# A change to a kernel

A Trainium2 kernel in raw Bass. Each change is traced through the code before it is run; then its result is given, and at the end why.

## The inputs

The reference program's inputs, by name, type and shape:

~~~text
L0_attn_x: float32 [1, 2048, 128]
L0_attn_Wq: float32 [128, 128]
L0_attn_Wk: float32 [128, 128]
L0_attn_Wv: float32 [128, 128]
L0_attn_Wo: float32 [128, 128]
L0_attn_gamma: float32 [128]
L0_attn_beta: float32 [128]
L0_ffn_ln1_w: float32 [128]
L0_ffn_ln2_w: float32 [128]
L0_ffn_Wq: float32 [128, 128]
L0_ffn_bq: float32 [128]
L0_ffn_Wk: float32 [128, 32]
L0_ffn_bk: float32 [32]
L0_ffn_Wv: float32 [128, 32]
L0_ffn_bv: float32 [32]
L0_ffn_qn_w: float32 [8]
L0_ffn_kn_w: float32 [8]
L0_ffn_Wg: float32 [8, 8]
L0_ffn_bg: float32 [8]
L0_ffn_Wo: float32 [128, 128]
L0_ffn_bo: float32 [128]
L0_ffn_Wr: float32 [128, 8]
L0_ffn_br: float32 [8]
L0_ffn_W1: float32 [8, 128, 512]
L0_ffn_b1: float32 [8, 512]
L0_ffn_W2: float32 [8, 256, 128]
L0_ffn_b2: float32 [8, 128]
~~~

## The kernel

This version passes the check below. Parts that the changes do not touch are left out, as marked.

~~~python
import numpy as np
from contextlib import ExitStack
import concourse.bass as bass
from concourse import mybir
F32 = mybir.dt.float32
BF16 = mybir.dt.bfloat16
I32 = mybir.dt.int32
U32 = mybir.dt.uint32
ALU = mybir.AluOpType
ACT = mybir.ActivationFunctionType
AX = mybir.AxisListType.X
P = 128
S = 2048
T = S // P
NH, HD = 16, 8
NKV = 4
HG = 4
NA = NH // HG
NG = 2 * NA
CH = 512
NC = S // CH
BPC = CH // P
NE, HID = 8, 256
# ... lines 24 to 32 left out
NT = S // P + NE - 1
ROW = P + 1
YRING = 4
LAG = 2
RING = 8
NBUF = 3
STAGED = 4
SLOT_GROUP = [0, 1, 4, 2, 5, 3, 6, 7]
SLOT_OF = [SLOT_GROUP.index(NA + a) for a in range(NA)]
# ... lines 42 to 45 left out
STEPS = [s for c in range(NC) for s in chunk_steps(c)]
NS = len(STEPS)
N = NS * NG
FIRST = [min(s for s in range(NS) if STEPS[s][0] == c) for c in range(NC)]
LAST = [max(s for s in range(NS) if STEPS[s][0] == c) for c in range(NC)]
DIAGONAL = [s for s in range(NS) if STEPS[s][1][0][0] >= BPC * STEPS[s][0]]
SEQ = [(slot, s) for c in range(NC) for slot in range(2) for s in range(FIRST[c], LAST[c] + 1)]
SEQ += [(slot, s) for slot in range(2, NG) for s in range(NS)]
INDEX = {step: n for n, step in enumerate(SEQ)}
CHUNKS = [(slot, STEPS[s][0]) for slot, s in SEQ if s in LAST]
CHUNK_NO = {chunk: k for k, chunk in enumerate(CHUNKS)}
def at(slot, s):
    return INDEX[slot, s]
def width(s):
    return sum(CH - q0 for kb, q0, col in STEPS[s][1])
def masked(n):
    return 2 * sum(len(STEPS[s][1]) for slot, s in SEQ[:n + 1] if s in DIAGONAL)
def ended(n):
# ... lines 64 to 69 stand in the diff
def item_width(i):
    qb, kc = ITEMS[i]
    return (qb % BPC + 1) * P if kc == qb // BPC else CH
def spread_maxima():
    out = [[] for _ in range(N)]
    for a, (first, end) in enumerate(MAX_SPAN):
        total = sum(width(SEQ[n][1]) + 400 for n in range(first, end))
        work = HG * sum(item_width(i) + 64 for i in range(len(ITEMS)))
# ... lines 78 to 83 stand in the diff
                u += 1
    return out
MAXIMA = spread_maxima()
def unit_number(unit):
    a, item, hh = unit
    return UNITS * a + HG * item + hh
def maxima_at(n):
    u = MAXIMA[n] if n < N else []
# ... lines 92 to 94 left out
def maxima_end(a, c):
    return max(n for n in range(N) for u in MAXIMA[n] if u[0] == a and ITEMS[u[1]][0] // BPC == c)
# ... lines 97 to 101 left out
    FRONT_AT[18 + 4 * c] = [("AV", c)]
PROLOGUE = [("X", 0), ("P", 0), ("P", 1), ("Q", 0), ("K", 0), ("X", 1), ("P", 2), ("P", 3), ("X", 2)]
VALUES_AT = {max(at(slot - 2, NS - 1), at(slot - 1, 0)) + 4: slot for slot in range(2, NG)}
SHIFT_AT = {}
# ... lines 106 to 125 stand in the diff
for j in range(NT + 2):
# ... lines 127 to 134 stand in the diff
    out = []
    ring = [4, 5, 7, 0, 1, 2, 3, 6]
    for i, w in enumerate(PROLOGUE):
        out.append((w, ring[i % 8], "A" if w[0] == "X" else "D"))
    free = 0
    for n in range(END):
        if n == 0:
            for bank in (0, 1, 2, 3):
                out.append((("scores", bank), bank, None))
        if n == LAG:
            out.append((("values", 0), 6, None))
        parts = maxima_at(n)
        for u in (*parts[0], *parts[1]):
            out.append((("unit", unit_number(u)), 4 + unit_number(u) % 2, "M"))
        if ended(n - LAG - 1) is not None:
            out.append((("turn", ended(n - LAG - 1)), 7, "D"))
        for u in parts[2]:
            out.append((("unit", unit_number(u)), 4 + unit_number(u) % 2, "M"))
        for name, k in works(n):
            if name == "M":
                if k < NT:
                    out.append((("up", k), 4, "D"))
                if 1 <= k <= NT:
                    out.append((("ut", k - 1), 5, "A"))
                if k >= 2:
                    out.append((("y", k - 2), 7, "D"))
            elif (name, k) in [w for ws in FRONT_AT.values() for w in ws]:
                out.append(((name, k), (4, 5, 7)[free % 3], "A" if name in ("X", "AV") else "D"))
                free += 1
            else:
                out.append(((name, k), 7, "A" if name in ("O", "G", "H", "E", "L") else "D"))
# ... lines 166 to 170 left out
READ = {r: {key: i for i, key in enumerate([k for k, b, x in USES if x == r])} for r in ("A", "D")}
def before_use():
    out, last = {}, {}
    for key, bank, reader in USES:
        out[key] = last.get(bank)
        last[bank] = key
# ... lines 177 to 181 left out
L_WA, L_WO, L_WG, L_BO, L_WR, L_BR = 0, 512, 640, 768, 896, 904
# ... lines 183 to 185 left out
def build(nc, x, front, late, const, W1, W2, b1, b2, out):
    with ExitStack() as ctx:
        def sb(name, shape, dt=F32):
            return ctx.enter_context(nc.sbuf_tensor(name, shape, dt))
        def sem(name):
            return ctx.enter_context(nc.semaphore(name))
        XN = sb("XN", [P, T, P])
        QA = sb("QA", [P, NBUF, NC, HG, CH], BF16)
        KA = sb("KA", [P, NBUF, NC, HG, CH], BF16)
        PR = sb("PR", [P, RING, 2, CH])
# ... lines 196 to 198 left out
        AOF = sb("AOF", [P, T, ROW])
# ... lines 200 to 203 left out
        LAT = sb("LAT", [P, NL])
# ... lines 205 to 217 left out
        HS = sb("HS", [P, 3, BPC * 20])
# ... lines 219 to 226 left out
        CNT = sb("CNT", [P, 4, NE])
        POSF = sb("POSF", [P, T])
        POS = sb("POS", [P, T], U32)
        EIDF = sb("EIDF", [P, NT])
        EID = sb("EID", [P, NT], I32)
        YIF = sb("YIF", [P, NT])
# ... lines 233 to 239 left out
        SPARE = CON[:, K_SPARE:K_SPARE + NT]
        TILE = CON[:, K_TILE:K_TILE + NT]
# ... lines 242 to 244 left out
        WA = LAT[:, L_WA:L_WA + 4 * P].rearrange("p (a n) -> p a n", a=4)
# ... lines 246 to 248 left out
        def flat(stack, b, dt=F32):
            f = stack[:, b, :, :, :].rearrange("p c h s -> p (c h s)")
            return f.bitcast(F32) if dt is F32 else f
        q2, k2 = flat(QA, 2), flat(KA, 2)
        RT = q2[:, 0:640].rearrange("p (t h d) -> p t h d", t=BPC, h=NH + NKV)
        HSQ = q2[:, 640:1280].rearrange("p (t h d) -> p t h d", t=BPC, h=NH + NKV)
        TMP = q2[:, 1280:1920].rearrange("p (a t h d) -> p a t h d", a=2, t=BPC, h=NH + NKV)
# ... lines 256 to 259 left out
        SP3 = [flat(s, 2, BF16)[:, half + i * PARTS * CH:half + (i + 1) * PARTS * CH]
               .rearrange("p (i n) -> p i n", i=PARTS) for s in (QA, KA) for i in range(2)]
        KS3 = flat(QA, 2, BF16)[:, half + 2 * PARTS * CH:half + 2 * PARTS * CH + 2 * PARTS * P]\
# ... lines 263 to 269 left out
        H2T = AOF
# ... lines 271 to 273 left out
        EQ = vf[:, P:P + NT * NE].rearrange("p (j e) -> p j e", j=NT)
        LG = vx[:, 0:4 * T * NE].rearrange("p (a t e) -> p a t e", a=4, t=T)
        TE = vx[0:PARTS * NE, 4 * T * NE:4 * T * NE + NT * P // 2].bitcast(BF16).rearrange("p (j n) -> p j n", j=NT)
        W1S = flat(QA, 2).rearrange("p (e n) -> p e n", e=NE)
        W2S = flat(KA, 2)[:, 0:2048].rearrange("p (e m n) -> p e m n", e=NE, m=2)
        XG = flat(KA, 2)[:, 2048:2048 + 3 * CH].rearrange("p (a n) -> p a n", a=3)
        XS = flat(QA, 0)[:, 0:NT * ROW].rearrange("p (t n) -> p t n", t=NT)
        k0 = flat(KA, 0)
        LNO = k0[:, 0:2 * CH].rearrange("p (a t n) -> p a t n", a=2, t=BPC)
        LNT = k0[:, 1024:1024 + S]
        SG = FC[:, 0, :].rearrange("p (a n) -> p a n", a=2)
        UA = FC[:, 1, :].rearrange("p (a n) -> p a n", a=2)
# ... lines 286 to 296 stand in the diff
        KPF = [nc.dram_tensor(f"k_shared_{c}", [PARTS, NKV, HD, CH], BF16, kind="Internal").ap() for c in range(NC)]
        XGD = nc.dram_tensor("expert_tokens", [NT * P, ROW], F32, kind="Internal").ap()
        YD = nc.dram_tensor("expert_outputs", [S + NT * P, P], F32, kind="Internal").ap()
        s_x = [sem(f"x_loaded_{c}") for c in range(NC)]
# ... lines 301 to 303 left out
        s_v = sem("vector_chain")
# ... lines 305 to 335 left out
        s_ex = sem("probabilities_ready")
# ... lines 337 to 339 left out
        s_pv = sem("value_products_done")
# ... lines 341 to 351 left out
        s_zd = sem("expert_tokens_zeroed")
# ... lines 353 to 357 left out
        s_h2 = sem("ffn_tile_normed")
        s_oh = sem("onehot_ready")
        s_cb = sem("tile_counts_ready")
        s_pos = sem("places_ready")
        s_eid = sem("tile_experts_ready")
        s_mv = sem("tokens_moved")
        s_xs = sem("expert_tokens_loaded")
# ... lines 365 to 367 left out
        s_y = [sem(f"expert_output_stored_{a}") for a in range(YRING)]
        s_yl = [sem(f"expert_outputs_loaded_{c}") for c in range(NC)]
        s_xr = sem("x_reloaded")
        s_v4 = sem("first_variances_ready")
        s_d4 = sem("first_deviations_inverted")
        s_ln = sem("ln_operand_ready")
        s_lt = sem("layernorm_turned")
# ... lines 375 to 380 stand in the diff
            engine.wait_ge(s_fl, FILL[key] + 1)
        def read(engine, key):
            sems = {"A": s_ra, "D": s_rd}
            engine.wait_ge(sems[READER[key]], READ[READER[key]][key] + 1)
# ... lines 385 to 392 left out
        def _(sp):
            xv = x[0].rearrange("(t p) n -> p t n", p=P)
            sp.dma_start(XN[:, 0:4, :], xv[:, 0:4, :]).then_inc(s_x[0], 16)
            sp.dma_start(CON[:, :], const).then_inc(s_kc, 16)
            for c in range(1, NC):
                sp.dma_start(XN[:, 4 * c:4 * c + 4, :], xv[:, 4 * c:4 * c + 4, :]).then_inc(s_x[c], 16)
# ... lines 399 to 402 left out
            def constant_shift(b):
                for i in range(2):
                    sp.dma_start(QA[STACK + i:STACK + i + 1, b, :, :, :].rearrange("p c h (t s) -> p (c h t) s", s=P),
# ... lines 406 to 413 left out
            def load(slot, c):
                b, g = slot % NBUF, SLOT_GROUP[slot]
                for j in range(PARTS):
                    sp.dma_start(QA[r * j:r * (j + 1), b, c, :, :].rearrange("p h s -> p (h s)"),
                                 QP[c][j, g].rearrange("d h s -> d (h s)").unsqueeze(1)
                                 .broadcast_to([HD, PARTS, HG * CH])).then_inc(s_st[b][c], 16)
                for j in range(PARTS):
                    if g < NKV:
# ... lines 422 to 434 left out
            def store_first(c, isk):
                m = NC + 2 * c + isk
                sp.wait_ge(s_lo, 2 * NC + 2 * c + isk + 1)
                dst = KPA[c][:, 0:NA] if isk else QP[c][:, NA:NG]
# ... lines 439 to 459 left out
            def shift(k):
                a, c = k // NC, k % NC
                b, n = SLOT_OF[a] % NBUF, HG * BPC
                read(sp, ("T", k))
                for i in range(2):
                    sp.dma_start(QA[STACK + i:STACK + i + 1, b, c, :, :].rearrange("p h (t s) -> p (h t) s", s=P),
                                 MROW[i * n:(i + 1) * n, k % 2, :]).then_inc(s_sh[b][c], 16)
            def event(name, k):
                if name == "load":
                    sp.wait_ge(s_sc, 2 * (at(k - NBUF, NS - 1) + 1))
                    for c in range(NC):
                        load(k, c)
                    if k == FFN_SLOT:
# ... lines 473 to 475 left out
                if name == "biases":
# ... lines 477 to 480 left out
                    sp.dma_start(XGD.rearrange("(j p) n -> p j n", p=P),
                                 ZERO[:, :].unsqueeze(1).broadcast_to([P, NT, ROW])).then_inc(s_zd, 16)
                if name == "experts":
                    sp.wait_ge(s_sc, 2 * at(FFN_SLOT + 1, 0))
                    sp.dma_start(W1S, W1).then_inc(s_moe, 16)
                    sp.dma_start(W2S, W2).then_inc(s_moe, 16)
                if name == "tokens":
# ... lines 488 to 508 stand in the diff
                sp.dma_start(ov[:, 4 * c:4 * c + 4, :], RS[:, 4 * c:4 * c + 4, :]).then_inc(s_out, 16)
            sp.wait_ge(s_out, 16 * NC)
        @block.gpsimd
        def _(gp):
            n_links = [0]
            def link(ins):
                n_links[0] += 1
                ins.then_inc(s_g, 1)
                gp.wait_ge(s_g, n_links[0])
            gp.memset(MHALF[:, :], -0.5).then_inc(s_half, 1)
            gp.memset(ONEB[:, :], 1.0).then_inc(s_1b, 1)
            for b in range(2):
                link(gp.memset(VA[:, b, :, :, :].rearrange("p t h n -> p (t h) n"), 0.0))
                gp.memset(VA[:, b, :, :, HD:HD + 1].rearrange("p t h n -> p (t h) n"), 1.0).then_inc(s_vz, 1)
            gp.wait_ge(s_half, 1)
            gp.wait_ge(s_vz, 2)
            def power(out_, in_, n, ready, number, done):
                gp.wait_ge(ready, number)
                gp.tensor_tensor(out_, in_, MHALF[:, 0:n], ALU.pow).then_inc(done, 1)
            def tiles(c):
                return slice(BPC * c, BPC * (c + 1))
            def rstd(c):
                power(ST[:, 1, tiles(c)], ST[:, 0, tiles(c)], BPC, s_var, c + 1, s_rstd)
            def rms(c):
                power(ST[:, 3, tiles(c)], ST[:, 2, tiles(c)], BPC, s_ms, c + 1, s_rms)
            def rope_second(c):
                qk = QKV[:, c % 2, :, 0:160].rearrange("p t (h d) -> p t h d", d=HD)
                r2, tmp = RT[:, :, :, H2:HD], TMP[:, 1, :, :, :]
                cos = FRC[:, F_COS:F_COS + T * H2].rearrange("p (t n) -> p t n", t=T)[:, tiles(c), :]
                sin = FRC[:, F_SIN:F_SIN + T * H2].rearrange("p (t n) -> p t n", t=T)[:, tiles(c), :]
                shape = [P, BPC, NH + NKV, H2]
                read(gp, ("P", 2 * c + 1))
                if c >= 1:
                    gp.wait_ge(s_qk, c)
                link(gp.tensor_tensor(r2, qk[:, :, :, 0:H2], sin.unsqueeze(2).broadcast_to(shape), ALU.mult))
                link(gp.tensor_tensor(tmp, qk[:, :, :, H2:HD], cos.unsqueeze(2).broadcast_to(shape), ALU.mult))
                gp.tensor_tensor(r2, r2, tmp, ALU.add).then_inc(s_r2, 1)
            def keep_values(c):
                v = QKV[:, c % 2, :, 160:192]
                for b in range(2):
                    gp.tensor_copy(VA[:, b, tiles(c), :, 0:HD],
                                   v[:, :, b * HD:(b + 1) * HD].unsqueeze(2).broadcast_to([P, BPC, HG, HD]))\
                      .then_inc(s_va, 1)
                gp.tensor_copy(VF[:, tiles(c), :], v).then_inc(s_vf, 1)
            def build_values(slot):
                g = SLOT_GROUP[slot]
                gp.wait_ge(s_pv, at(slot - 2, NS - 1) + 1)
                dst = VA[:, slot % 2, :, :, 0:HD]
                if g < NKV:
                    gp.wait_ge(s_vf, NC)
                    src = VF[:, :, g * HD:(g + 1) * HD].unsqueeze(2).broadcast_to([P, T, HG, HD])
                else:
                    read(gp, ("AV", NC - 1))
                    src = VXA[:, :, (g - NA) * 32:(g - NA + 1) * 32].rearrange("p t (h d) -> p t h d", h=HG)
                gp.tensor_copy(dst, src).then_inc(s_va, 1)
            def masks(n):
                s = SEQ[n][1]
                for p in range(2):
                    gp.wait_ge(s_ex, 2 * n + p + 1)
                    for kb, q0, col0 in STEPS[s][1]:
                        v = PR[:, (2 * n + p) % RING, :, col0:col0 + P]
                        gp.affine_select(out=v, in_=v, compare_op=ALU.is_ge, fill=0.0, base=0,
# ... lines 571 to 581 left out
            keep_values(1)
            def biased(c):
                filled(gp, ("X", NC - 1))
                gp.wait_ge(s_lc, 16)
# ... lines 586 to 592 stand in the diff
                if n == 1:
                    rope_second(2)
                    rms(3)
                    keep_values(2)
# ... lines 597 to 599 left out
                if n == 20:
                    link(gp.memset(ZERO[:, :], 0.0))
                    gp.sem_inc(s_zz, 1)
                if n in VALUES_AT:
                    build_values(VALUES_AT[n])
                if n in (30, 32, 34, 36):
                    biased((30, 32, 34, 36).index(n))
                for o, ws in FFN_AT.items():
# ... lines 608 to 621 stand in the diff
                for w, j in MOE_AT.get(n, ()):
                    if w == "M" and j >= 2:
                        i = j - 2
                        if i == 0:
                            gp.wait_ge(s_yi, 1)
                        read(gp, ("y", i))
                        gp.indirect_dma_start(YD, bass.IndirectOffsetOnAxis(YI[:, i:i + 1], 0), YS[:, i % YRING, :], None)\
                          .then_inc(s_y[i % YRING], 16)
        @block.scalar
        def _(act):
            act.dma_start(FRC[:, :], front).then_inc(s_fc, 16)
            def turned(c):
                filled(act, ("X", c))
                act.activation(XTF[:, c * CH:(c + 1) * CH], PS[:, BANK["X", c], :], ACT.Copy).then_inc(s_ra, 1)
            def squares(c):
                read(act, ("P", 2 * c + 1))
# ... lines 638 to 641 left out
            def first_part(n):
                key, dst, factor = source(n)
                filled(act, key)
# ... lines 645 to 652 left out
                act.activation(dst[:, 0, :], PS[:, BANK[key], 0:w], ACT.Copy, scale=factor).then_inc(s_hi, 1)
# ... lines 654 to 663 left out
            def values_first(c):
                filled(act, ("AV", c))
                act.wait_ge(s_lo, 2 * NC)
                act.activation(VXA[:, BPC * c:BPC * (c + 1), :].rearrange("p t (g d) -> p t g d", d=HD),
                               PS[:, BANK["AV", c], :].rearrange("p (t d g) -> p t g d", t=BPC, d=HD), ACT.Copy)\
                   .then_inc(s_ra, 1)
            def work(name, k):
                key = (name, k)
                bank = PS[:, BANK[key], :] if key in BANK else None
# ... lines 673 to 686 left out
                if name == "O":
                    filled(act, key)
                    if k >= 1:
                        filled(act, ("W", k - 1))
                    act.activation(O1T, bank, ACT.Copy).then_inc(s_ra, 1)
                if name == "G":
                    filled(act, key)
                    if k >= 1:
                        act.wait_ge(s_gt, k)
                    act.activation(GE, bank, ACT.Tanh, bias=HBG, scale=0.5).then_inc(s_ra, 1)
                if name == "W":
                    read(act, key)
                    if k >= 1:
                        act.wait_ge(s_m2, k)
                    act.activation(SQX, XN[:, BPC * k:BPC * (k + 1), :].rearrange("p t n -> p (t n)"), ACT.Square)\
                       .then_inc(s_q2, 1)
                if name == "H":
                    filled(act, key)
                    if k >= 1:
                        filled(act, ("R", k - 1))
                    act.activation(XTC, bank, ACT.Copy, scale=col(C_LN2)).then_inc(s_ra, 1)
                if name == "E":
                    filled(act, key)
                    if k >= 3:
                        filled(act, ("up", BPC * (k - 2) - 1))
                    w = P * min(BPC, NT - BPC * k)
                    act.activation(XG[:, k % 3, 0:w], bank[:, 0:w], ACT.Copy, scale=col(C_LN2)).then_inc(s_ra, 1)
                if name == "L":
                    filled(act, key)
                    act.activation(LNT[:, k * CH:(k + 1) * CH], bank, ACT.Identity, bias=HBETA, scale=HGAMMA)\
                       .then_inc(s_ra, 1)
                if name == "M":
                    if k < NT:
                        filled(act, ("up", k))
                        if k >= 2:
                            read(act, ("up", k - 2))
                        act.activation(SG[:, k % 2, :], PS[:, 4, HID:2 * HID], ACT.Tanh, scale=0.5).then_inc(s_us, 1)
                    if 1 <= k <= NT:
                        i = k - 1
                        filled(act, ("ut", i))
                        if i >= 2:
                            filled(act, ("y", i - 2))
                        act.activation(UT[:, i % 2, :], PS[:, 5, 0:2 * P], ACT.Copy, scale=0.5).then_inc(s_ra, 1)
            for n in range(END):
                for p in range(2):
                    if n < N:
                        if n >= RING // 2:
                            act.wait_ge(s_pv, n - RING // 2 + 1)
                        act.wait_ge(s_sc, 2 * n + p + 1)
                        if n == 0 and p == 0:
                            act.wait_ge(s_const, 1)
# ... lines 738 to 748 stand in the diff
                before = BEFORE_USE[key]
                if before is None:
                    return
                if before[0] == "unit":
                    pe.wait_ge(s_mr, before[1] + 1)
                elif READER[before] in ("A", "D"):
                    read(pe, before)
            def turn_xn(c):
                pe.wait_ge(s_xn, c + 1)
                for i in range(BPC):
                    last = pe.transpose(PS[:, BANK["X", c], i * P:(i + 1) * P], XN[:, BPC * c + i, :], ID)
                last.then_inc(s_fl, 1)
            def project(k):
                c = k // 2
                read(pe, ("X", c))
                pe.wait_ge(s_wn, 1)
                for i in range(2):
                    t = 2 * k + i
                    last = pe.matmul(PS[:, BANK["P", k], i * 192:(i + 1) * 192], XTF[:, t * P:(t + 1) * P], WN[:, :],
                                     start=True, stop=True)
                last.then_inc(s_fl, 1)
            def turn_q(c):
                pe.wait_ge(s_qk, c + 1)
                for i in range(BPC):
                    last = pe.transpose(PS[:, BANK["Q", c], i * P:(i + 1) * P],
                                        RQ[:, i, :], ID)
                last.then_inc(s_fl, 1)
            def turn_k(c):
                pe.transpose(PS[:, BANK["K", c], 0:P],
                             RK, ID).then_inc(s_fl, 1)
            def max_unit(unit):
# ... lines 780 to 785 left out
                bank = PS[:, 4 + u % 2, :]
# ... lines 787 to 789 left out
                for r in range(0, P, STRIP):
                    q = qb % BPC * P + r
                    last = pe.matmul(bank[r:r + STRIP, 0:w], QA[0:STACK, b, c, hh, q:q + STRIP],
# ... lines 793 to 801 left out
            def scores(n, p):
# ... lines 803 to 808 left out
                else:
                    pe.wait_ge(s_ex, 2 * (n - 1) + p + 1)
                if p == 0 and s == FIRST[c]:
                    loaded(slot, c)
                    pe.wait_ge(s_one, 16 * (2 if slot < 2 else 3))
                    if ffn:
                        pe.wait_ge(s_cs, 32 * (2 if slot < FFN_SLOT else 3))
# ... lines 816 to 827 left out
            def values(n):
# ... lines 829 to 837 left out
                pe.wait_ge(s_ex, 2 * n + 2)
# ... lines 839 to 845 left out
                last.then_inc(s_pv, 1)
# ... lines 847 to 852 left out
            experts = []
            def expert(j):
                if j < NT:
                    if j == 0:
                        pe.wait_ge(s_eid, 1)
# ... lines 858 to 885 left out
            def work(name, k):
# ... lines 887 to 905 left out
                if name == "AV":
                    for i in range(BPC):
                        t = BPC * k + i
                        last = pe.matmul(bank[:, i * P:(i + 1) * P], XTF[:, t * P:(t + 1) * P], WA[:, 2, :],
# ... lines 910 to 915 left out
                if name == "O":
                    read(pe, ("turn", CHUNK_NO[FFN_SLOT, k]))
                    for i in range(BPC):
                        last = pe.transpose(bank[:, i * P:(i + 1) * P], AOF[:, BPC * k + i, 0:P], ID)
                    last.then_inc(s_fl, 1)
                if name == "G":
                    read(pe, ("O", k))
                    pe.matmul(bank, LAT[:, L_WG:L_WG + P], O1T, start=True, stop=True).then_inc(s_fl, 1)
                if name == "W":
# ... lines 925 to 930 left out
                if name == "H":
                    pe.wait_ge(s_h2, k + 1)
                    for i in range(BPC):
                        last = pe.transpose(bank[:, i * P:(i + 1) * P], H2T[:, BPC * k + i, 0:P], ID)
                    last.then_inc(s_fl, 1)
                if name == "R":
                    read(pe, ("H", k))
# ... lines 938 to 941 left out
                if name == "N":
# ... lines 943 to 945 left out
                if name == "B":
# ... lines 947 to 950 left out
                if name == "E":
                    pe.wait_ge(s_xs, 16)
                    for i in range(min(BPC, NT - BPC * k)):
                        last = pe.transpose(bank[:, i * P:(i + 1) * P], XS[:, BPC * k + i, 0:P], ID)
                    last.then_inc(s_fl, 1)
                if name == "L":
                    pe.wait_ge(s_ln, k + 1)
# ... lines 958 to 963 stand in the diff
                work(name, k)
            for n in range(END):
                parts = maxima_at(n)
                for p in range(2):
                    if n < N:
# ... lines 969 to 971 left out
                if 0 <= n - LAG < N:
                    values(n - LAG)
                if ended(n - LAG - 1) is not None:
                    turn(ended(n - LAG - 1))
                for unit in parts[2]:
# ... lines 977 to 990 stand in the diff
            def link(ins):
                n_links[0] += 1
                ins.then_inc(s_v, 1)
                dve.wait_ge(s_v, n_links[0])
            def tiles(c):
                return slice(BPC * c, BPC * (c + 1))
# ... lines 997 to 1003 left out
            def statistics(c):
                dve.wait_ge(s_x[c], 16)
                moments(lambda t: XN[:, t, :], c)
                dve.tensor_scalar(ST[:, 0, tiles(c)], MV[:, tiles(c), 1], 1e-5, None, ALU.add).then_inc(s_var, 1)
            def normed(c):
                dve.wait_ge(s_rstd, c + 1)
                for t in range(BPC * c, BPC * (c + 1)):
                    last = dve.tensor_scalar(XN[:, t, :], XN[:, t, :], MV[:, t, 0:1], ST[:, 1, t:t + 1],
                                             ALU.subtract, ALU.mult)
                last.then_inc(s_xn, 1)
                link(dve.tensor_tensor(ST[:, 2, tiles(c)], ST[:, 1, tiles(c)], ST[:, 1, tiles(c)], ALU.mult))
                link(dve.tensor_tensor(ST[:, 2, tiles(c)], ST[:, 2, tiles(c)], MV[:, tiles(c), 1], ALU.mult))
                dve.tensor_scalar(ST[:, 2, tiles(c)], ST[:, 2, tiles(c)], 1e-6, None, ALU.add).then_inc(s_ms, 1)
            def evict(c):
# ... lines 1018 to 1022 left out
                for i in range(BPC):
                    k = 2 * c + i // 2
                    if i % 2 == 0:
                        filled(dve, ("P", k))
                    last = dve.scalar_tensor_tensor(QKV[:, c % 2, i, :],
                                                    PS[:, BANK["P", k], i % 2 * 192:(i % 2 + 1) * 192],
                                                    ST[:, 3, BPC * c + i:BPC * c + i + 1], FRC[:, F_B:F_B + 192],
                                                    ALU.mult, ALU.add)
                    if i % 2:
                        last.then_inc(s_rd, 1)
            def rope_first(c):
                qk = QKV[:, c % 2, :, 0:160].rearrange("p t (h d) -> p t h d", d=HD)
                r1, tmp = RT[:, :, :, 0:H2], TMP[:, 0, :, :, :]
                cos = FRC[:, F_COS:F_COS + T * H2].rearrange("p (t n) -> p t n", t=T)[:, tiles(c), :]
                sin = FRC[:, F_SIN:F_SIN + T * H2].rearrange("p (t n) -> p t n", t=T)[:, tiles(c), :]
                shape = [P, BPC, NH + NKV, H2]
                read(dve, ("P", 2 * c + 1))
# ... lines 1040 to 1055 left out
            def head_norm(c):
# ... lines 1057 to 1059 left out
                scale = HS[:, 1, :].rearrange("p (t h) -> p t h", t=BPC)
# ... lines 1061 to 1068 left out
            def remainder(n):
# ... lines 1070 to 1074 left out
                dve.scalar_tensor_tensor(RES[:, n % 2, 0:w], PS[:, BANK[key], 0:w], factor, dst[:, 0, :],
                                         ALU.mult, ALU.subtract).then_inc(s_res, 1)
# ... lines 1077 to 1088 left out
            dve.tensor_scalar(WN[:, :], FRC[:, F_W:F_W + 192], col(C_LN1), None, ALU.mult).then_inc(s_wn, 1)
# ... lines 1090 to 1103 left out
            dve.tensor_scalar(KNS, col(C_KN), SCALE, None, ALU.mult).then_inc(s_const, 1)
# ... lines 1105 to 1121 left out
            dve.tensor_scalar(WOH, WOH, 0.5, None, ALU.mult).then_inc(s_const, 1)
            def max_unit(unit):
# ... lines 1124 to 1127 left out
                dve.reduce_max(MP[:, BPC * (HG * (qb // BPC) + hh) + qb % BPC, kc:kc + 1],
                               PS[:, 4 + u % 2, 0:item_width(item)], AX).then_inc(s_mr, 1)
            def shift_parts(k):
# ... lines 1131 to 1134 left out
                if k >= 1:
                    filled(dve, ("T", k - 1))
# ... lines 1137 to 1141 left out
            def copy_out(k):
                slot, c = CHUNKS[k]
                dve.wait_ge(s_pv, at(slot, LAST[c]) + 1)
                if k >= 2:
                    filled(dve, ("turn", k - 2))
                dve.tensor_copy(OT[:, k % 2, :], PS[:, 6, :]).then_inc(s_oe, 1)
            def normalise(k):
                slot, c = CHUNKS[k]
                g = SLOT_GROUP[slot]
                filled(dve, ("turn", k))
                o = PS[:, 7, :].rearrange("p (k h n) -> p k h n", k=BPC, h=HG)
                dve.reciprocal(RL[:, k % 2, :, :], o[:, :, :, HD]).then_inc(s_rl, 1)
                dve.wait_ge(s_rl, k + 1)
                if g < NKV:
                    dst = AOF[:, tiles(c), g * 32:(g + 1) * 32]
                else:
                    dst = AOA[:, tiles(c), (g - NA) * 32:(g - NA + 1) * 32]
                dve.tensor_tensor(dst.rearrange("p t (h d) -> p t h d", h=HG), o[:, :, :, 0:HD],
                                  RL[:, k % 2, :, :].unsqueeze(3).broadcast_to([P, BPC, HG, HD]), ALU.mult)\
                   .then_inc(s_rd, 1)
            def router():
# ... lines 1163 to 1167 left out
                link(dve.tensor_tensor(LG[:, 2, :, :], LG[:, 1, :, :], rank, ALU.mult))
# ... lines 1169 to 1171 left out
            def places(bank):
                count, tiles_, first, end = (CNT[:, a, :] for a in range(4))
# ... lines 1174 to 1177 left out
                link(dve.tensor_reduce(tiles_, more, AX, ALU.add))
                before = LG[:, 2, 0:NE, :]
                link(dve.tensor_tensor(before, tiles_.unsqueeze(1).broadcast_to([P, NE, NE]), BEFORE, ALU.mult))
                link(dve.tensor_reduce(first, before, AX, ALU.add))
                link(dve.tensor_tensor(end, first, tiles_, ALU.add))
                link(dve.tensor_scalar(first, first, float(P), None, ALU.mult))
                dve.tensor_tensor(LG[:, 0, :, :], bank[:, 0:T * NE].rearrange("p (t e) -> p t e", t=T),
                                  first.unsqueeze(1).broadcast_to([P, T, NE]), ALU.add).then_inc(s_rd, 1)
                read(dve, ("B", 0))
# ... lines 1187 to 1192 stand in the diff
                link(dve.tensor_scalar(EIDF[:, :], EIDF[:, :], float(NE - 1), None, ALU.min))
                link(dve.tensor_copy(EID[:, :], EIDF[:, :]))
                r = PARTS * NE
                link(dve.tensor_tensor(EQ[0:r], EIDF[0:r, :].unsqueeze(2).broadcast_to([r, NT, NE]),
                                       TILE[0:r, 0:NE].unsqueeze(1).broadcast_to([r, NT, NE]), ALU.is_equal))
                link(dve.tensor_tensor(EQ[0:r], EQ[0:r], OWN.unsqueeze(1).broadcast_to([r, NT, NE]), ALU.mult))
                link(dve.tensor_reduce(YIF[0:r, :], EQ[0:r], AX, ALU.add))
                dve.tensor_copy(TE, YIF[0:r, :].unsqueeze(2).broadcast_to([r, NT, P])).then_inc(s_eid, 1)
            def output_rows():
                dve.wait_ge(s_xs, 16)
                number = XS[:, :, P]
                link(dve.tensor_scalar(YIF[:, :], number, 0.0, None, ALU.is_equal))
                link(dve.tensor_tensor(YIF[:, :], YIF[:, :], SPARE, ALU.mult))
                link(dve.tensor_tensor(YIF[:, :], YIF[:, :], number, ALU.add))
                link(dve.tensor_scalar(YIF[:, :], YIF[:, :], -1.0, None, ALU.add))
                dve.tensor_copy(YI[:, :], YIF[:, :]).then_inc(s_yi, 1)
            def work(name, k):
                key = (name, k)
                bank = PS[:, BANK[key], :] if key in BANK else None
# ... lines 1212 to 1224 left out
                if name == "T":
                    filled(dve, key)
# ... lines 1227 to 1231 left out
                if name == "W":
                    filled(dve, key)
                    dve.wait_ge(s_xb, NC)
                    xn = XN[:, tiles(k), :].rearrange("p t n -> p (t n)")
                    dve.tensor_tensor(xn, bank, xn, ALU.add).then_inc(s_rd, 1)
                if name == "R":
                    filled(dve, key)
                    dve.tensor_tensor(LG[:, 0, tiles(k), :], bank[:, 0:BPC * NE].rearrange("p (t e) -> p t e", t=BPC),
                                      LAT[:, L_BR:L_BR + NE].unsqueeze(1).broadcast_to([P, BPC, NE]), ALU.add)\
                       .then_inc(s_rd, 1)
                    if k == NC - 1:
                        read(dve, key)
                        router()
                if name == "N":
                    filled(dve, key)
                    dve.tensor_copy(CB, bank[:, 0:1].broadcast_to([P, P])).then_inc(s_rd, 1)
                    read(dve, key)
                    dve.sem_inc(s_cb, 1)
                if name == "B":
                    filled(dve, key)
                    places(bank)
                if name == "M":
                    if k < NT:
                        dve.wait_ge(s_us, k + 1)
                        if k >= 2:
                            filled(dve, ("ut", k - 2))
                        dve.scalar_tensor_tensor(UA[:, k % 2, :], SG[:, k % 2, :], 1.0, PS[:, 4, 0:HID],
                                                 ALU.add, ALU.mult).then_inc(s_rd, 1)
                    if k >= 2:
                        i = k - 2
                        filled(dve, ("y", i))
                        if i >= YRING:
# ... lines 1264 to 1274 stand in the diff
                        dve.tensor_scalar(ST[:, 6, tiles(k)], ST[:, 6, tiles(k)], 1.0 / P, 1e-6, ALU.mult, ALU.add)\
                           .then_inc(s_m2, 1)
                for w, k in FFN_AT.get(n - 3, ()):
                    if w == "W":
                        dve.wait_ge(s_r6, k + 1)
# ... lines 1280 to 1290 stand in the diff
                    for i in range(BPC):
                        t = BPC * k + i
# ... lines 1293 to 1298 stand in the diff
                    parts_at.setdefault(maxima_end(a, c), []).append(NC * a + c)
            for n in range(END):
                parts = maxima_at(n)
                for unit in (*parts[0], *parts[1]):
                    max_unit(unit)
                if ended(n - LAG) is not None:
                    copy_out(ended(n - LAG))
                if ended(n - LAG - 1) is not None:
                    normalise(ended(n - LAG - 1))
                for unit in parts[2]:
                    max_unit(unit)
                for k in parts_at.get(n, ()):
                    shift_parts(k)
# ... lines 1312 to 1317 stand in the diff
                    link(dve.tensor_tensor(BF, BF, BP[:, 0, :], ALU.subtract))
                    link(dve.tensor_copy(BP[:, 1, :], BF))
# ... lines 1320 to 1339 stand in the diff
        'L0_ffn_bv', 'L0_ffn_qn_w', 'L0_ffn_kn_w', 'L0_ffn_Wg', 'L0_ffn_bg', 'L0_ffn_Wo', 'L0_ffn_bo',
        'L0_ffn_Wr', 'L0_ffn_br', 'L0_ffn_W1', 'L0_ffn_b1', 'L0_ffn_W2', 'L0_ffn_b2']
def rope_tables():
    inv = (np.float32(1.0) / np.float32(10000.0) ** (np.arange(0, HD, 2, dtype=np.float32) / np.float32(HD)))
    f = np.arange(S, dtype=np.float32)[:, None] * inv.astype(np.float32)[None, :]
# ... lines 1345 to 1373 left out
def pack_const():
# ... lines 1375 to 1386 left out
    a[:, K_SPARE:K_SPARE + NT] = P * np.arange(NT)[None, :] + p[:, None] + S + 1
    a[:, K_TILE:K_TILE + NT] = np.arange(NT)[None, :]
# ... lines 1389 to 1391 left out
def kernel(**inputs):
# ... lines 1393 to 1401 left out
    for name, a in named:
        arrays[f"in_{name}"] = a
        args.append(nc.dram_tensor(f"in_{name}", a.shape, mybir.dt.from_np(a.dtype), kind="ExternalInput").ap())
# ... lines 1405 to 1408 left out
~~~

## The check

Each version is built for the chip and then run in the instruction-level simulator with its race detector on. The run must end, and the outputs must be finite and agree with the reference within bounds. A version can fail by a data race, a semaphore race, a deadlock, NaN or inf, wrong values, a read of memory that it has not written, or a refusal by the build. The simulator fills memory that was never written with NaN and refuses most reads of bytes that still belong to an earlier tile. The race detector takes semaphore waits and drains, with what follows from them, as order. Queue order serves between TensorE's matmuls and transposes, except in the row-tile case below; on another engine it does not order a compute instruction's write after an earlier compute instruction's read, whatever the distance. It also counts as data races, when nothing orders them, two engines on one PSUM bank and 32-partition quadrant, reads included; two matmuls from different row tiles of one tiling mode into one bank and quadrant; and two Pool instructions in which different Q7 cores both read or both write the same 16 partitions, the cores being counted from each operand's start partition. A wait on an engine's compute instruction covers its earlier compute instructions. Most reads of SBUF or PSUM bytes last written under another tensor's name are refused, padding included.

## Change 1, to the kernel above

~~~diff
--- before.py
+++ after.py
@@ -64,6 +64,18 @@
     if 0 <= n < N and SEQ[n][1] in LAST:
         return CHUNK_NO[SEQ[n][0], LAST.index(SEQ[n][1])]
     return None
+FFN_SLOT = SLOT_GROUP.index(NKV - 1)
+FFN_AT = {}
+for k in range(NC):
+    n = at(FFN_SLOT, LAST[k]) + LAG + 2
+    for name, later in (("O", 0), ("G", 2), ("W", 5), ("H", 9), ("R", 11)):
+        FFN_AT.setdefault(n + later, []).append((name, k))
+ROUTED = n + 11
+FFN_AT[ROUTED + 2] = [("N", 0)]
+FFN_AT[ROUTED + 4] = [("B", 0)]
+SCATTER = ROUTED + 5
+MOE0 = at(NG - 1, 8)
+HOLD = (ROUTED + 1, ROUTED + 5)
 ITEMS = [(qb, kc) for qb in range(T) for kc in range(qb // BPC + 1)]
 UNITS = len(ITEMS) * HG
 MAX_SPAN = [(34, at(2, 13)), (at(2, 14), at(4, 5)), (at(4, 6), at(5, 23)), (at(5, 24), at(7, 5))]
@@ -78,6 +90,8 @@
         u = done = own = 0
         for n in range(first, end):
             own += width(SEQ[n][1]) + 400
+            if n in HOLD:
+                continue
             while u < UNITS and (n == end - 1 or done * total < own * work):
                 out[n].append((a, u // HG, u % HG))
                 done += item_width(u // HG) + 64
@@ -106,20 +120,6 @@
 for a in range(NA):
     for c in range(NC):
         SHIFT_AT.setdefault(maxima_end(a, c) + 2, []).append(("T", NC * a + c))
-FFN_SLOT = SLOT_GROUP.index(NKV - 1)
-FFN_AT = {}
-for k in range(NC):
-    n = at(FFN_SLOT, LAST[k]) + LAG + 3
-    FFN_AT[n] = [("O", k)]
-    FFN_AT[n + 2] = [("G", k)]
-    FFN_AT[n + 5] = [("W", k)]
-    FFN_AT[n + 8] = [("H", k)]
-    FFN_AT[n + 10] = [("R", k)]
-ROUTED = n + 10
-FFN_AT[ROUTED + 2] = [("N", 0)]
-FFN_AT[ROUTED + 4] = [("B", 0)]
-SCATTER = ROUTED + 6
-MOE0 = at(NG - 1, 8)
 MOE_AT = {}
 for k in range((NT + BPC - 1) // BPC):
     MOE_AT.setdefault(MOE0 - 3 + 4 * k, []).append(("E", k))
@@ -127,8 +127,9 @@
     MOE_AT.setdefault(MOE0 + j, []).append(("M", j))
 LN_AT = {}
 for k in range(NC):
-    LN_AT.setdefault(at(NG - 1, LAST[k]) + LAG + 4, []).append(("L", k))
+    LN_AT.setdefault(at(NG - 1, LAST[k]) + LAG + 7, []).append(("L", k))
 END = N + LAG + 8
+PROJECT_AT = {at(NG - 1, NS - 2): 0, at(NG - 1, NS - 1): 1}
 def works(n):
     return [w for table in (FRONT_AT, SHIFT_AT, FFN_AT, LN_AT, MOE_AT) for w in table.get(n, ())]
 def bank_uses():
@@ -286,11 +287,9 @@
         UT = FC[:, 2, :].rearrange("p (a n) -> p a n", a=2)
         YS = FC[:, 3, :].rearrange("p (a n) -> p a n", a=YRING)
         XR = VA[:, 0, :, :, :].rearrange("p t h n -> p t (h n)")
-        prf = PR[:, :, :, :].rearrange("p a b c -> p (a b c)")
-        YN = prf[:, 0:S].rearrange("p (t n) -> p t n", t=T)
-        TH = prf[:, S:2 * S].rearrange("p (t n) -> p t n", t=T)
-        G2 = prf[:, 2 * S:3 * S].rearrange("p (t n) -> p t n", t=T)
-        RS = prf[:, 3 * S:4 * S].rearrange("p (t n) -> p t n", t=T)
+        YN = AOF[:, :, 0:P]
+        TH = flat(QA, 2)[:, 0:S].rearrange("p (t n) -> p t n", t=T)
+        RS = flat(QA, 2)[:, S:2 * S].rearrange("p (t n) -> p t n", t=T)
         PS = ctx.enter_context(nc.psum_tensor("PS", [P, 8, CH], F32))
         QP = [nc.dram_tensor(f"q_parts_{c}", [PARTS, NG, HD, HG, CH], BF16, kind="Internal").ap() for c in range(NC)]
         KPA = [nc.dram_tensor(f"k_parts_{c}", [PARTS, NA, HD, HG, CH], BF16, kind="Internal").ap() for c in range(NC)]
@@ -375,6 +374,8 @@
         s_so = sem("first_attention_projected")
         s_f = sem("ffn_out_ready")
         s_fs = sem("ffn_tanh_ready")
+        s_g2 = sem("ffn_silu_ready")
+        s_rs = sem("product_ready")
         s_o = sem("result_ready")
         s_out = sem("result_stored")
         def filled(engine, key):
@@ -488,21 +489,21 @@
                     sp.wait_ge(s_mv, 16 * T)
                     sp.wait_ge(s_sc, 2 * (at(NG - 2, LAST[2]) + 1))
                     sp.dma_start(XS, XGD.rearrange("(j p) n -> p j n", p=P)).then_inc(s_xs, 16)
+                if name == "y":
+                    for a in range(YRING):
+                        sp.wait_ge(s_y[a], 16 * ((NT + YRING - 1 - a) // YRING))
+                    yv = YD[0:S].rearrange("(t p) n -> p t n", p=P)
+                    for c in range(NC):
+                        sp.dma_start(YN[:, 4 * c:4 * c + 4, :], yv[:, 4 * c:4 * c + 4, :]).then_inc(s_yl[c], 16)
                 if name == "x":
                     sp.wait_ge(s_pv, at(NG - 1, 0))
                     sp.dma_start(XR, xv).then_inc(s_xr, 16)
             events = [(at(j - NBUF, NS - 1) + 2, "load", j) for j in range(NBUF, NG)]
             events += [(n + 1, "shift", k) for n, ws in SHIFT_AT.items() for _, k in ws]
-            events += [(50, "biases", 0), (at(FFN_SLOT + 1, 2), "experts", 0), (SCATTER + 10, "tokens", 0),
-                       (at(NG - 1, 7), "x", 0)]
+            events += [(50, "biases", 0), (at(FFN_SLOT + 1, 2), "experts", 0), (SCATTER + T + 1, "tokens", 0),
+                       (at(NG - 1, 7), "x", 0), (MOE0 + NT + 2, "y", 0)]
             for _, name, k in sorted(events):
                 event(name, k)
-            for a in range(YRING):
-                sp.wait_ge(s_y[a], 16 * ((NT + YRING - 1 - a) // YRING))
-            sp.wait_ge(s_pv, N)
-            yv = YD[0:S].rearrange("(t p) n -> p t n", p=P)
-            for c in range(NC):
-                sp.dma_start(YN[:, 4 * c:4 * c + 4, :], yv[:, 4 * c:4 * c + 4, :]).then_inc(s_yl[c], 16)
             ov = out[0].rearrange("(t p) n -> p t n", p=P)
             for c in range(NC):
                 sp.wait_ge(s_o, c + 1)
@@ -586,7 +587,7 @@
                 gp.tensor_tensor(XN[:, tiles(c), :], XN[:, tiles(c), :],
                                  LAT[:, L_BO:L_BO + P].unsqueeze(1).broadcast_to([P, BPC, P]), ALU.add).then_inc(s_xb, 1)
             gate_at = {n + 9: k for n, ws in FFN_AT.items() for w, k in ws if w == "O"}
-            first_at = {n: k for n, ws in LN_AT.items() for _, k in ws}
+            first_at = {n - 2: k for n, ws in LN_AT.items() for _, k in ws}
             for n in range(END):
                 if n < N and SEQ[n][1] in DIAGONAL:
                     masks(n)
@@ -608,14 +609,14 @@
                     for w, k in ws:
                         if w == "W" and o + 2 == n:
                             power(ST[:, 7, tiles(k)], ST[:, 6, tiles(k)], BPC, s_m2, k + 1, s_r6)
-                if SCATTER <= n < SCATTER + 8:
-                    for t in (2 * (n - SCATTER), 2 * (n - SCATTER) + 1):
-                        if t == 0:
-                            gp.wait_ge(s_pos, 1)
-                            gp.wait_ge(s_zd, 16)
-                            gp.wait_ge(s_h2, NC)
-                        gp.indirect_dma_start(XGD, bass.IndirectOffsetOnAxis(POS[:, t:t + 1], 0), H2T[:, t, :], None)\
-                          .then_inc(s_mv, 16)
+                if SCATTER <= n < SCATTER + T:
+                    t = n - SCATTER
+                    if t == 0:
+                        gp.wait_ge(s_pos, 1)
+                        gp.wait_ge(s_zd, 16)
+                        gp.wait_ge(s_h2, NC)
+                    gp.indirect_dma_start(XGD, bass.IndirectOffsetOnAxis(POS[:, t:t + 1], 0), H2T[:, t, :], None)\
+                      .then_inc(s_mv, 16)
                 if n in first_at:
                     k = first_at[n]
                     power(ST[:, 5, tiles(k)], ST[:, 4, tiles(k)], BPC, s_v4, k + 1, s_d4)
@@ -738,11 +739,14 @@
                         w = width(SEQ[n][1])
                         act.activation(PR[:, (2 * n + p) % RING, :, 0:w], PS[:, 2 * p:2 * p + 2, 0:w], ACT.Exp)\
                            .then_inc(s_ex, 1)
+                if n == at(NG - 1, NS - 1):
+                    filled(act, ("up", NT - 1))
+                    for c in range(NC):
+                        act.wait_ge(s_f, c + 1)
+                        act.activation(TH[:, 4 * c:4 * c + 4, :], XN[:, 4 * c:4 * c + 4, :], ACT.Tanh, scale=0.5)\
+                           .then_inc(s_fs, 1)
                 for name, k in works(n):
                     work(name, k)
-            for c in range(NC):
-                act.wait_ge(s_f, c + 1)
-                act.activation(TH[:, 4 * c:4 * c + 4, :], XN[:, 4 * c:4 * c + 4, :], ACT.Tanh, scale=0.5).then_inc(s_fs, 1)
         @block.tensor
         def _(pe):
             def free(key):
@@ -958,6 +962,13 @@
                     for i in range(BPC):
                         last = pe.transpose(bank[:, i * P:(i + 1) * P], LNO[:, k % 2, i, :], ID)
                     last.then_inc(s_fl, 1)
+            def project_first(c, bank):
+                read(pe, ("L", c))
+                for i in range(BPC):
+                    t = BPC * c + i
+                    last = pe.matmul(PS[:, bank, i * P:(i + 1) * P], LNT[:, t * P:(t + 1) * P], WA[:, 3, :],
+                                     start=True, stop=True)
+                last.then_inc(s_so, 1)
             pe.wait_ge(s_kc, 16)
             pe.wait_ge(s_cast, 2)
             for name, k in PROLOGUE:
@@ -977,14 +988,13 @@
                     max_unit(unit)
                 for name, k in works(n):
                     work(name, k)
-            pe.wait_ge(s_ex, 2 * N)
-            for c in range(NC):
-                read(pe, ("L", c))
-                for i in range(BPC):
-                    t = BPC * c + i
-                    last = pe.matmul(PS[:, c, i * P:(i + 1) * P], LNT[:, t * P:(t + 1) * P], WA[:, 3, :],
-                                     start=True, stop=True)
-                last.then_inc(s_so, 1)
+                if n in PROJECT_AT:
+                    c = PROJECT_AT[n]
+                    read(pe, ("ut" if c else "up", NT - 1))
+                    project_first(c, 4 + c)
+            for c in (2, 3):
+                pe.wait_ge(s_ex, 2 * N)
+                project_first(c, c - 2)
         @block.vector
         def _(dve):
             n_links = [0]
@@ -1187,6 +1197,8 @@
                 link(dve.tensor_tensor(LG[:, 0, :, :], LG[:, 0, :, :], LG[:, 3, :, :], ALU.mult))
                 link(dve.tensor_reduce(POSF[:, :], LG[:, 0, :, :], AX, ALU.add))
                 dve.tensor_copy(POS[:, :], POSF[:, :]).then_inc(s_pos, 1)
+            def tile_experts():
+                end = CNT[:, 3, :]
                 link(dve.tensor_tensor(EQ, TILE.unsqueeze(2).broadcast_to([P, NT, NE]),
                                        end.unsqueeze(1).broadcast_to([P, NT, NE]), ALU.is_ge))
                 link(dve.tensor_reduce(EIDF[:, :], EQ, AX, ALU.add))
@@ -1264,11 +1276,11 @@
                             dve.wait_ge(s_y[i % YRING], 16 * (i // YRING))
                         dve.tensor_copy(YS[:, i % YRING, :], PS[:, 7, 0:P]).then_inc(s_rd, 1)
             def late(n):
-                for w, k in FFN_AT.get(n - 3, ()):
+                for w, k in FFN_AT.get(n - 2, ()):
                     if w == "G":
                         read(dve, ("G", k))
                         dve.scalar_tensor_tensor(O1T, GE, 1.0, O1T, ALU.add, ALU.mult).then_inc(s_gt, 1)
-                for w, k in FFN_AT.get(n - 1, ()):
+                for w, k in FFN_AT.get(n - 2, ()):
                     if w == "W":
                         dve.wait_ge(s_q2, k + 1)
                         link(dve.tensor_reduce(ST[:, 6, tiles(k)], SQX.rearrange("p (t n) -> p t n", t=BPC), AX, ALU.add))
@@ -1280,11 +1292,11 @@
                         for t in range(BPC * k, BPC * (k + 1)):
                             last = dve.tensor_scalar(H2T[:, t, 0:P], XN[:, t, :], ST[:, 7, t:t + 1], None, ALU.mult)
                         last.then_inc(s_h2, 1)
-                for w, k in LN_AT.get(n + 1, ()):
+                for w, k in LN_AT.get(n + 3, ()):
                     read(dve, ("turn", CHUNK_NO[NG - 1, k]))
                     moments(lambda t: AOA[:, t, :], k)
                     dve.tensor_scalar(ST[:, 4, tiles(k)], MV[:, tiles(k), 1], 1e-5, None, ALU.add).then_inc(s_v4, 1)
-                for w, k in LN_AT.get(n, ()):
+                for w, k in LN_AT.get(n + 1, ()):
                     dve.wait_ge(s_d4, k + 1)
                     if k >= 2:
                         filled(dve, ("L", k - 2))
@@ -1293,6 +1305,10 @@
                         last = dve.tensor_scalar(LNO[:, k % 2, i, :], AOA[:, t, :], MV[:, t, 0:1], ST[:, 5, t:t + 1],
                                                  ALU.subtract, ALU.mult)
                     last.then_inc(s_ln, 1)
+            def silu(c):
+                dve.wait_ge(s_fs, c + 1)
+                dve.scalar_tensor_tensor(TH[:, tiles(c), :], TH[:, tiles(c), :], 1.0, XN[:, tiles(c), :], ALU.add, ALU.mult)\
+                   .then_inc(s_g2, 1)
             parts_at = {}
             for a in range(NA):
                 for c in range(NC):
@@ -1312,6 +1328,14 @@
                 late(n)
                 for name, k in works(n):
                     work(name, k)
+                if n == at(NG - 1, NS - 1):
+                    for c in range(NC):
+                        dve.wait_ge(s_yl[c], 16)
+                        dve.tensor_tensor(XN[:, tiles(c), :], XN[:, tiles(c), :], YN[:, tiles(c), :], ALU.add).then_inc(s_f, 1)
+                if n == N + 1:
+                    silu(0)
+                if n == N + 5:
+                    silu(1)
                 if n == 56:
                     dve.wait_ge(s_bl, 32)
                     link(dve.tensor_copy(BP[:, 0, :], BF))
@@ -1320,20 +1344,20 @@
                     dve.tensor_tensor(BP[:, 2, :], BF, BP[:, 1, :], ALU.subtract).then_inc(s_bp, 1)
                     dve.wait_ge(s_kc, 16)
                     link(dve.tensor_copy(H2T[:, :, P], TOK))
-                if n == MOE0 - 1:
+                if n == MOE0 - 3:
+                    tile_experts()
+                if n == MOE0 - 2:
                     output_rows()
+            for c in (2, 3):
+                silu(c)
             dve.wait_ge(s_xr, 16)
             for c in range(NC):
-                f = XN[:, tiles(c), :]
-                dve.wait_ge(s_yl[c], 16)
-                dve.tensor_tensor(f, f, YN[:, tiles(c), :], ALU.add).then_inc(s_f, 1)
-            for c in range(NC):
-                dve.wait_ge(s_fs, c + 1)
-                link(dve.scalar_tensor_tensor(G2[:, tiles(c), :], TH[:, tiles(c), :], 1.0, XN[:, tiles(c), :],
-                                              ALU.add, ALU.mult))
                 dve.wait_ge(s_so, c + 1)
-                link(dve.tensor_tensor(RS[:, tiles(c), :], PS[:, c, :].rearrange("p (t n) -> p t n", t=BPC),
-                                       G2[:, tiles(c), :], ALU.mult))
+                dve.wait_ge(s_g2, c + 1)
+                bank = (4, 5, 0, 1)[c]
+                dve.tensor_tensor(RS[:, tiles(c), :], PS[:, bank, :].rearrange("p (t n) -> p t n", t=BPC), TH[:, tiles(c), :],
+                                  ALU.mult).then_inc(s_rs, 1)
+                dve.wait_ge(s_rs, c + 1)
                 dve.tensor_tensor(RS[:, tiles(c), :], RS[:, tiles(c), :], XR[:, tiles(c), :], ALU.add).then_inc(s_o, 1)
 _INS = ['L0_attn_x', 'L0_attn_Wq', 'L0_attn_Wk', 'L0_attn_Wv', 'L0_attn_Wo', 'L0_attn_gamma', 'L0_attn_beta',
         'L0_ffn_ln1_w', 'L0_ffn_ln2_w', 'L0_ffn_Wq', 'L0_ffn_bq', 'L0_ffn_Wk', 'L0_ffn_bk', 'L0_ffn_Wv',
~~~

### Trace

1. Hunks in order.
- FFN tables move up: O is at +LAG+2, and G, W, H, R follow at 2, 5, 9, 11. `SCATTER = ROUTED + 5`, and `HOLD` is new.
- `spread_maxima` skips the `HOLD` steps.
- The old FFN tables are removed.
- `LN_AT` moves to +LAG+7, and `PROJECT_AT` is new.
- `YN` becomes `AOF[:, :, 0:P]`. `TH` and `RS` move into `flat(QA, 2)`, and `G2` is dropped.
- New semaphores are `s_g2` and `s_rs`.
- SP: the `YN` loads become event "y" without `wait_ge(s_pv, N)`, and "tokens" moves.
- Pool: `first_at` moves to n-2, and the scatter issues one tile per step.
- ScalarE: the four Tanh move into step N-1.
- PE: `project_first` writes banks 4, 5, 0, 1.
- DVE: `tile_experts` is split off, the `late` offsets shift, the XN+YN add moves to step N-1, `silu` is new, and the tail is rewritten.

2. Numbers. T=16, NC=4, NT=23, NG=8, FFN_SLOT=5, so FFN_SLOT % NBUF = 2. `chunk_steps` is left out, so NS is not printed. N=8·NS and MOE0=7·NS+8. `END = N + LAG + 8` = N+10. L3 sits at (N-1)+2+7 = N+8 < END, so all four L works are emitted. M steps run MOE0..MOE0+24. The passing END already requires NS ≥ 23, and `MAX_SPAN` uses `at(5, 24)`.

3. Placement of the XN+YN add. DVE waits on `s_yl` at step N-1 = at(7, NS-1). SP's "y" waits on `s_y` for all 23 stores. The last store needs `read(gp, ("y", 22))`, which DVE increments at M24, position 32 of slot 7. The add comes after `works(n)`, so DVE needs NS-1 ≥ 32; a smaller NS makes DVE wait on itself. The causal area per slot is the sum over c of 4c·512 plus 512+384+256+128, which is 12288+5120 = 17408 columns, or 34 widths of 512. So NS ≥ 34, since `PR` holds at most CH columns per step, and M24 precedes N-1. PE fills "y" 22 at that same step, and Pool issues its store there, so no cycle forms.

4. Banks 4 and 5 for the projection. PROJECT_AT gives c=0 at N-2 and c=1 at N-1. Bank 4 is read by ScalarE (`SG`, incrementing `s_us`) and by DVE (`UA`, incrementing `s_rd`). `read(pe, ("up", NT - 1))` waits on DVE's read, which follows `dve.wait_ge(s_us, k + 1)`, so both readers are covered. Bank 5 has the single reader ScalarE, and `read(pe, ("ut", 22))` covers it. Maxima end at at(7,5), earlier on PE and behind the `free` waits.

5. Can `read(pe, ("L", c))` be met in time? L0 must be issued by PE at or before N-2, and L1 at or before N-1. L_k sits at LAST[k]+9 in slot 7. Chunks 2 and 3 follow LAST[1], and they cover 4096+1280 and 6144+1280 columns, at least 25 steps. That exceeds 9, so L0 and L1 lie well ahead. For c=2,3, `pe.wait_ge(s_ex, 2 * N)` covers the last Exp reads of banks 0 and 1, and these calls come after the loop, which contains L3.

6. `YN` written into `AOF` by DMA. The earlier readers of `H2T = AOF` are PE's O and H transposes and the Pool scatters. The chain for the scatters is `s_mv` = 16·T, then the XS load, `s_xs`, E, up and y on PE, the DVE copy, the YD store, `s_y`, and SP. SP itself also waits on `s_mv` in "tokens" (SCATTER+17) before "y". PE's O and H transposes precede its "y" fill, and a wait on that fill covers PE's earlier instructions. `normalise` writes AOF only for g < NKV, which ends with slot 5, and slots 6 and 7 write AOA. DVE's H2T writes are behind `s_h2`. The dropped `s_pv` wait protected `PR`, which YN no longer uses. The read uses the AOF name, and the DMA writes columns 0:128 of all 16 tiles.

7. `TH` and `RS` over `W1S`. `flat(QA, 2)` holds 4·4·512 bf16 = 4096 fp32, and TH plus RS fill it exactly (2·2048). W1S spans the whole buffer and is read by the up matmuls. ScalarE's `filled(act, ("up", NT - 1))` precedes the first TH write. RS is written by DVE after `s_g2`, which follows `s_fs` and therefore that wait. Slot 7 uses buffer 1 and slot 6 uses buffer 0, so no score matmul reads buffer 2 at this point. How `expert(j)` reads W1S is left out; the "up" fill is its printed completion mark.

8. Tanh and silu chain. ScalarE at N-1 issues Exp first, then waits on `s_f` 1..4. DVE raises these at N-1 after `s_yl`, without needing any later ScalarE work. Its `normalise` and `late` steps before that point depend on PE and ScalarE steps ≤ N-2.
- The in-place XN add follows earlier readers. ScalarE's Square is covered by `s_q2`. DVE's H2T multiply is covered through `s_h2`, the scatter, and the chain ending in `s_yl`.
- `silu(c)` waits on `s_fs` c+1, with increments in order 0, 1 (N+1, N+5 < END), then 2, 3.
- The tail waits on `s_so` c+1 (PE order is c=0,1,2,3, banks 4,5,0,1, matching the tuple), `s_g2` and `s_rs`. Every DVE read-after-write has a wait.
- DVE reads bank 4 or 5 while PE may write bank 0, 1 or 7, which are different banks.

9. LN offsets for chunk k, with e = at(7, LAST[k]). `normalise` runs at e+3. Moments run at L-3 = e+6, Pool's power at e+7, LNO at e+8, and PE's L at e+9, an ascending order. The `read(dve, ("turn", ...))` wait follows its own increment. `filled(dve, ("L", k - 2))` guards the LNO slot, and L_{k-2} is far earlier. For k=3, e+9 = N+8.

10. FFN offsets. The turn is normalised at LAST+3 and O sits at LAST+4. G is at O+2, the gate multiply at O+4 and W at O+5. The square reduce is at W+2 on DVE, the same step index as Pool's power, which only waits on `s_m2`. H2T is at W+3 = O+8 and H at O+9. `setdefault` keeps colliding entries, but `FFN_AT[ROUTED + 2]` and `+4` overwrite; they lie after the last R, so nothing is lost. Could chunk 1's O overtake chunk 0's W? ScalarE's O waits on `filled(act, ("W", k - 1))`. Chunk 1 has at least 7 steps, more than 5. H_k against R_{k-1} needs a spacing above 2, which holds. `gate_at` at O+9 is not used in the printed lines.

11. Scatter and routing. ROUTED = 6·NS-1+4+11 = 6·NS+14. B is at +18, the scatter runs +19..+34, "tokens" is at +36, and the first E is at 7·NS+5 ≥ 6·NS+39. `s_mv` still totals 16·16. `HOLD` holds 6·NS+15 and +19, neither equal to end-1 of a span (at(7,5)-1), so all units are emitted.

12. `tile_experts` at MOE0-3. `end` was written under `link` in `places`. `s_eid` is first awaited at MOE0. `output_rows` at MOE0-2 overwrites `YIF` straight after the `TE` copy reads it; is that write ordered after the read? The copy increments `s_eid` and DVE does not wait on it. `output_rows` begins with `dve.wait_ge(s_xs, 16)`, then writes all of `YIF` in the `is_equal` instruction. The XS load depends on `s_mv` and `s_sc` for slot 6, both older than MOE0-3. Before the change the copy ran in `places`, followed by many DVE self-waits. An intervening wait on a later DVE compute instruction would close it, so step 7·NS+6 needs a look.
- Maxima stop at 7·NS+4, and `shift_parts` for the last chunk falls at `maxima_end` = 7·NS+4, before the copy.
- Its T work is at +2 = 7·NS+6 = MOE0-2. It runs in `works(n)` between the copy and `output_rows`, and its DVE body is left out beyond `filled`.
- `copy_out` and `normalise` carry a self-wait, `dve.wait_ge(s_rl, k + 1)` after the reciprocal, at LAST+3. Chunk 0's width of 1280 needs at least 3 steps. With LAST[0]=2 the normalise is at +5, before the copy, and moments follow at +8. With LAST[0]=3 it falls at +6 and covers the copy.
- The sum of minimal steps is 3+7+11+15 = 36. NS=36 places "tokens" three steps before "x" at 7·NS+7... and E0 at +41, which settles nothing about LAST[0].

13. Weighing. No deadlock is found, and the aliases in steps 6 and 7 are closed by printed waits. The open item is the `YIF` write after the `TE` read on DVE. Queue order does not cover it under the check, and no printed self-wait lies between them unless chunk 0 ends at step 3. Steps that hold several `(kb, q0, col)` blocks point to packed diagonals and a 3-step chunk 0, which leaves the pair unordered. A data race on `YIF` is the expected first failure, and a pass is the alternative.

Verdict before the run: it fails with a data race (chance of passing: 42 in 100).

### Result

The version failed with a data race.

~~~text
RaceCondition: Single-core race (core 0)
WRITE(YIF) without proper synchronization with prior op READ(YIF) which is DVE instruction #1078, but this WRITE is only synchronized with DVE instructions through #1077.
Prior Instruction I-18691 : DVE TensorCopy wait:S[vector_chain]>=114 out=[dt.bfloat16@VXA_set+1024:[[4096, 24], [1, 2944]]] in=[dt.float32@YIF_set:[[23, 24], [1, 23], [0, 128]]]  update:S[tile_experts_ready]++1
Current Instruction I-18696 : DVE TensorScalarPtr wait:S[expert_tokens_loaded]>=16 out=[dt.float32@YIF_set:[[23, 128], [1, 23]]] in=[dt.float32@QA_set+128:[[12288, 128], [129, 23]], 0] op0=AluOpType.is_equal reverse0=False op1=AluOpType.bypass reverse1=False apply_transpose=False is_tensor_scalar_addr=False is_scalar_tensor_tensor=False is_tensor_tensor_scan=False negate_second_output=False  update:S[vector_chain]++1
~~~

## Trying a fix

Step 12 found it: DVE #1078, the `TE` copy, reads `YIF`; the `is_equal` write in `output_rows` is ordered only through #1077. The copy already raises `s_eid`, so waiting for 1 there orders exactly this pair and leaves the new step split intact.

~~~diff
--- before.py
+++ after.py
@@ -1212,4 +1212,5 @@
                 dve.tensor_copy(TE, YIF[0:r, :].unsqueeze(2).broadcast_to([r, NT, P])).then_inc(s_eid, 1)
             def output_rows():
+                dve.wait_ge(s_eid, 1)
                 dve.wait_ge(s_xs, 16)
                 number = XS[:, :, P]
~~~

The only printed increment of `s_eid` is on the `TE` copy, issued one step earlier on the same engine, so the wait ends and orders the read before every later `YIF` write. No link count changes and no cycle arises. The risk left is a fault this one hid, in the moved additions, `silu` or projections at the end. Their printed waits look complete, but some bodies are left out. Chance of passing: 80 in 100.

The patched version passed the check.

The pass confirms that the wait on `s_eid` closes the reported pair and that no other fault showed in the simulator; the patched version was not run on a chip. The patch cures the fault. It gives up only the chance that `output_rows` starts before the `TE` copy has ended, and keeps every part of the change. The same wait at the end of `tile_experts` would also serve.

## Why change 1 failed

The deciding rule comes from the check: on any engine other than TensorE, VectorE included, queue order does not order a compute instruction's write after an earlier compute instruction's read. In the passing kernel the copy closed `places` at ROUTED+4, and later self-waits, such as `dve.wait_ge(s_rl, k + 1)` in `normalise`, covered it before `MOE0 - 1`.

Harm on a chip is unsettled. The Trainium skill ("VectorE: DVE Perf Modes") measures stale data for a same-engine read after a write and says an instruction that is not held may start early; neither measures this write after a read.

The trace in hindsight. The verdict before the run was right, and step 12 decided it.

False in step 12: "places "tokens" three steps before "x" at 7·NS+7": with NS=36, "tokens" is at 6·36+36 = 252 and "x" at 259, seven steps apart. Also false there: "`copy_out` and `normalise` carry a self-wait". Only `normalise` has `dve.wait_ge(s_rl, k + 1)`; `copy_out`, at LAST+2, waits on PE alone.

Step 12 rested on the left-out `chunk_steps` and "T" body; step 13 guessed a 3-step chunk 0. Steps 7 and 10 also leaned on left-out lines. The message settles the doubt about the self-wait. The patched version's pass supports steps 3 to 11 in simulation.

To carry over. When blocks are moved closer together on an engine other than TensorE, look for reads that the engine itself does not wait on, such as a last instruction whose semaphore is meant for another engine. Check that a wait on the read or on a later compute instruction, a drain, or an order that follows from them stands before the next write to the bytes it reads.
